# A change to a kernel

A Trainium2 kernel in Tile. Each change is traced through the code before it is run; then its result is given, and at the end why.

## The inputs

From the reference program:

~~~python
kernel_name = 'mk_sandwich_d1_jaxref_r8_e9f66d'
~~~

The reference program's inputs, by name, type and shape:

~~~text
L0_attn_x: float32 [1, 2048, 256]
L0_attn_wq_codes: float32 [256, 2048]
L0_attn_wq_scales: float32 [8, 2048]
L0_attn_bq: float32 [2048]
L0_attn_wk_codes: float32 [256, 2048]
L0_attn_wk_scales: float32 [8, 2048]
L0_attn_bk: float32 [2048]
L0_attn_wv_codes: float32 [256, 2048]
L0_attn_wv_scales: float32 [8, 2048]
L0_attn_bv: float32 [2048]
L0_attn_wo_codes: float32 [2048, 256]
L0_attn_wo_scales: float32 [64, 256]
L0_attn_bo: float32 [256]
L0_ffn_Wr: float32 [256, 8]
L0_ffn_Wg: float32 [8, 256, 176]
L0_ffn_Wu: float32 [8, 256, 176]
L0_ffn_Wd: float32 [8, 176, 256]
~~~

## The kernel

This version passes the check below.

~~~python
from contextlib import ExitStack
import concourse.bass as bass
import concourse.tile as tile
from concourse import bass_isa, mybir
from concourse.masks import make_identity
from concourse._compat import with_exitstack
F32 = mybir.dt.float32
F32R = mybir.dt.float32r
BF = mybir.dt.bfloat16
HP = mybir.dt.float16
I32 = mybir.dt.int32
U32 = mybir.dt.uint32
AF = mybir.ActivationFunctionType
ALU = mybir.AluOpType
AX = mybir.AxisListType
PSUM = bass.MemoryType.PSUM
DRAM = bass.MemoryType.DRAM
S = 2048
D = 256
NH = 16
F = NH * 128
NT = S // 128
E = 8
I = 176
EI = E * I
NCH = EI // 128
EPS = 1e-5
ISQ = 1.0 / 128.0 ** 0.5
XS = 1024.0
PS = 16384.0
@with_exitstack
def sandwich(
    ctx: ExitStack,
    tc: tile.TileContext,
    x: bass.AP,
    wq_codes: bass.AP,
    wq_scales: bass.AP,
    bq: bass.AP,
    wk_codes: bass.AP,
    wk_scales: bass.AP,
    bk: bass.AP,
    wv_codes: bass.AP,
    wv_scales: bass.AP,
    bv: bass.AP,
    wo_codes: bass.AP,
    wo_scales: bass.AP,
    bo: bass.AP,
    wr: bass.AP,
    wg: bass.AP,
    wu: bass.AP,
    wd: bass.AP,
    sel: bass.AP,
    out: bass.AP,
):
    nc = tc.nc
    const = ctx.enter_context(tc.tile_pool(name="const", bufs=1))
    dram = ctx.enter_context(tc.tile_pool(name="dram", bufs=1, space=DRAM))
    ot_d = [dram.tile([128, NH, 2, 512], HP, name=f"ot_d{b}") for b in range(4)]
    nhalf = const.tile([128, 4], F32)
    nc.gpsimd.memset(nhalf, -0.5)
    bqT = const.tile([128, NH], F32)
    bkT = const.tile([128, NH], F32)
    sig = const.tile([128, 4], F32)
    def rstd_of(mv, n, pool):
        v = pool.tile([128, n], F32, name="ln_v")
        nc.vector.tensor_scalar(v, mv[:, :, 1], EPS, None, ALU.add)
        r = pool.tile([128, n], F32, name="ln_r")
        nc.gpsimd.tensor_tensor(r, v, nhalf[:, :n], ALU.pow)
        return r
    small = ctx.enter_context(tc.tile_pool(name="small", bufs=4))
    attn_ctx = ExitStack()
    xpool = attn_ctx.enter_context(tc.tile_pool(name="xT", bufs=1))
    xnT = xpool.tile([128, NT, 4, 128], HP)
    wpool = attn_ctx.enter_context(tc.tile_pool(name="w", bufs=2))
    stage = attn_ctx.enter_context(tc.tile_pool(name="stage", bufs=1))
    def load_w(g, which, stage):
        codes, scales = {
            "q": (wq_codes, wq_scales),
            "k": (wk_codes, wk_scales),
            "v": (wv_codes, wv_scales),
        }[which]
        cols = bass.ts(g, 512)
        sc = stage.tile([128, 2, 512], F32, name="st_s")
        sv = scales.rearrange("(kc b) n -> b kc n", b=4)
        for b in range(4):
            nc.gpsimd.dma_start(
                out=sc[32 * b : 32 * b + 32],
                in_=sv[b : b + 1, :, cols].to_broadcast([32, 2, 512]),
            )
        cd = stage.tile([128, 2, 512], F32, name="st_c")
        nc.gpsimd.dma_start(
            out=cd, in_=codes.rearrange("(kc p) n -> p kc n", p=128)[:, :, cols]
        )
        if which == "v":
            nc.gpsimd.tensor_scalar(sc, sc, sig[:, 1:2], 1.0, ALU.mult, ALU.mult)
        else:
            nc.gpsimd.tensor_scalar(sc, sc, 1.0 / XS, 1.0, ALU.mult, ALU.mult)
        w = wpool.tile([128, 2, 512], BF, name="w" + which)
        nc.gpsimd.tensor_tensor(w, cd, sc, ALU.mult)
        return w
    W = {}
    def get_w(g, pool):
        if g < NH // 4 and g not in W:
            W[g] = {w: load_w(g, w, pool) for w in ("k", "q", "v")}
    psS = attn_ctx.enter_context(tc.tile_pool(name="psS", bufs=3, space=PSUM))
    psA = attn_ctx.enter_context(tc.tile_pool(name="psA", bufs=1, space=PSUM))
    kqv = attn_ctx.enter_context(tc.tile_pool(name="kqv", bufs=2))
    soft = attn_ctx.enter_context(tc.tile_pool(name="soft", bufs=2))
    with tc.tile_pool(name="start", bufs=2) as st:
        smax = st.tile([128, 128], F32, bufs=1)
        nc.scalar.dma_start(
            out=smax, in_=wv_scales.rearrange("b (c n) -> (b c) n", n=128)
        )
        xv = x.rearrange("b (c t p) d -> p (b c) t d", p=128, t=4)
        xts = []
        for c in range(4):
            xt = st.tile([128, 4, D], F32, name="xt")
            nc.sync.dma_start(out=xt, in_=xv[:, c])
            xts.append(xt)
            if c == 0:
                nc.scalar.dma_start(out=bqT, in_=bq.rearrange("(h p) -> p h", p=128))
                nc.scalar.dma_start(out=bkT, in_=bk.rearrange("(h p) -> p h", p=128))
                sm = st.tile([128, 4], F32, bufs=1)
                nc.vector.tensor_reduce(sm[:, 0:1], smax, AX.X, ALU.max)
                nc.vector.tensor_scalar(sm[:, 1:2], sm[:, 0:1], 1e-30, None, ALU.max)
                nc.gpsimd.partition_all_reduce(
                    sm[:, 2:3], sm[:, 1:2], 128, bass_isa.ReduceOp.max
                )
                nc.vector.tensor_scalar(
                    sm.bitcast(I32)[:, 3:4],
                    sm.bitcast(I32)[:, 2:3],
                    0x7F800000,
                    None,
                    ALU.bitwise_and,
                )
                nc.vector.tensor_scalar(
                    sig[:, 2:3], sm[:, 3:4], 0.125, None, ALU.mult
                )
                nc.vector.reciprocal(sig[:, 0:1], sig[:, 2:3])
                nc.vector.tensor_scalar(
                    sig[:, 1:2], sig[:, 0:1], 1.0 / XS, None, ALU.mult
                )
            mv = st.tile([128, 4, 2], F32, name="mv")
            for t in range(4):
                bs = st.tile([128, 6], F32, name="bs", bufs=4)
                nc.vector.bn_stats(bs, xt[:, t, :])
                nc.vector.bn_aggr(mv[:, t, :], bs)
            r = rstd_of(mv, 4, st)
            r2 = st.tile([128, 4], F32, name="r2")
            nc.vector.tensor_scalar(r2, r, XS, None, ALU.mult)
            xn = st.tile([128, 4, D], F32, name="xn")
            for t in range(4):
                nc.vector.tensor_scalar(
                    xn[:, t, :], xt[:, t, :], mv[:, t, 0:1], r2[:, t : t + 1],
                    ALU.subtract, ALU.mult,
                )
            xhl = st.tile([128, 4, 2, D], HP, name="xhl")
            nc.scalar.copy(xhl[:, :, 0, :], xn)
            nc.vector.tensor_tensor(xhl[:, :, 1, :], xn, xhl[:, :, 0, :], ALU.subtract)
            nc.sync.dma_start_transpose(
                out=xnT[:, 4 * c : 4 * c + 4].rearrange("p t j q -> p (t j) q"),
                in_=xhl.rearrange("p t l d -> p (t l d)"),
            )
        get_w(0, st)
    pt = attn_ctx.enter_context(tc.tile_pool(name="pt", bufs=2))
    K = {}
    Q = {}
    V = {}
    def proj_qk(which, h, b):
        w = W[h // 4][which]
        bias = (bqT if which == "q" else bkT)[:, h : h + 1]
        ps = psA.tile([128, 512], F32, name="pj")
        col = bass.ts(h % 4, 128)
        n = 0
        for kc in range(2):
            for hl in range(2):
                nc.tensor.matmul(
                    ps, w[:, kc, col], xnT[:, 4 * b : 4 * b + 4, hl * 2 + kc, :],
                    start=(n == 0), stop=(n == 3),
                )
                n += 1
        t = kqv.tile([128, 2, 512], F32R, name=which + "T", bufs=8 if which == "k" else 2)
        nc.scalar.activation(t[:, 0, :], ps, AF.Identity, bias=bias)
        nc.vector.scalar_tensor_tensor(
            t[:, 1, :], ps, bias, t[:, 0, :].bitcast(F32), ALU.add, ALU.subtract
        )
        (Q if which == "q" else K)[(h, b)] = t
    def proj_v(p, t0, n):
        w = W[p // 2]["v"]
        col = bass.ts(p % 2, 256)
        ps = psA.tile([128, 512], F32, name="pj")
        for j in range(n):
            i = 0
            for kc in range(2):
                for hl in range(2):
                    nc.tensor.matmul(
                        ps[:, bass.ts(j, 256)], xnT[:, t0 + j, hl * 2 + kc, :],
                        w[:, kc, col], start=(i == 0), stop=(i == 3),
                    )
                    i += 1
        if t0 % 4 == 0:
            V[(p, t0 // 4)] = kqv.tile([128, 2, 4, 256], HP, name="v", bufs=7)
        v = V[(p, t0 // 4)]
        sl = slice(t0 % 4, t0 % 4 + n)
        psv = ps[:, : n * 256].rearrange("p (t d) -> p t d", d=256)
        nc.scalar.copy(v[:, 0, sl, :], psv)
        nc.vector.tensor_tensor(v[:, 1, sl, :], psv, v[:, 0, sl, :], ALU.subtract)
    PT = {}
    def scores_half(h, t, half, m):
        q = Q[(h, t // 4)]
        qc = bass.ts(t % 4, 128)
        s = psS.tile([128, 2, 512], F32, name="s")
        for j in range(2):
            k = K[(h, 2 * half + j)]
            nc.tensor.matmul(s[:, j, :], q[:, 0, qc], k[:, 0, :], start=True, stop=False)
            nc.tensor.matmul(s[:, j, :], q[:, 0, qc], k[:, 1, :], start=False, stop=False)
        for j in range(2):
            k = K[(h, 2 * half + j)]
            nc.tensor.matmul(s[:, j, :], q[:, 1, qc], k[:, 0, :], start=False, stop=True)
        nc.vector.tensor_reduce(
            m[:, half : half + 1], s.rearrange("p a b -> p (a b)"), AX.X, ALU.max
        )
        return s
    def negmax(m):
        nc.vector.tensor_scalar(
            m[:, 2:3], m[:, 0:1], m[:, 1:2], -ISQ, ALU.max, ALU.mult
        )
    def softmax(h, t, ss, m):
        p = soft.tile([128, S], F32, name="p")
        for half in range(2):
            nc.scalar.activation(
                p[:, bass.ts(half, 1024)], ss[half].rearrange("p a b -> p (a b)"),
                AF.Exp, bias=m[:, 2:3], scale=ISQ, accum_out=m[:, 3 + half : 4 + half],
            )
        return p
    def high_part(h, t, m, p):
        nc.vector.tensor_scalar(
            m[:, 5:6], m[:, 3:4], m[:, 4:5], 1.0 / PS, ALU.add, ALU.mult
        )
        nc.vector.reciprocal(m[:, 6:7], m[:, 5:6])
        hl = soft.tile([128, 2, S], HP, name="hl")
        nc.scalar.activation(hl[:, 0, :], p, AF.Copy, scale=m[:, 6:7])
        if t % 4 == 0:
            PT[(h, t // 4)] = pt.tile([128, 4, 32, 128], HP, name="pt")
        nc.sync.dma_start_transpose(
            out=PT[(h, t // 4)][:, t % 4, 0:16, :], in_=hl[:, 0, :]
        )
        return hl
    def low_part(h, t, m, p, hl, half):
        c = bass.ts(half, 1024)
        nc.vector.scalar_tensor_tensor(
            hl[:, 1, c], p[:, c], m[:, 6:7], hl[:, 0, c], ALU.mult, ALU.subtract
        )
        if half == 1:
            nc.sync.dma_start_transpose(
                out=PT[(h, t // 4)][:, t % 4, 16:32, :], in_=hl[:, 1, :]
            )
    pvps = {}
    def pv_part(h, b, c0, c1):
        d = PT[(h, b)]
        if c0 == 0:
            pvps[(h, b)] = psA.tile([128, 512], F32, name="pv")
        ps = pvps[(h, b)]
        dc = bass.ts(h % 2, 128)
        for c in range(c0, c1):
            v = V[(h // 2, c // 4)]
            vh, vl = v[:, 0, c % 4, dc], v[:, 1, c % 4, dc]
            nc.tensor.matmul(ps, vh, d[:, :, c, :], start=(c == 0), stop=False)
            nc.tensor.matmul(ps, vh, d[:, :, 16 + c, :], start=False, stop=False)
            nc.tensor.matmul(ps, vl, d[:, :, c, :], start=False, stop=(c == 15))
        if c1 == 16:
            o = soft.tile([128, 2, 512], HP, name="o")
            nc.scalar.activation(o[:, 0, :], ps, AF.Copy, scale=1.0 / PS)
            nc.vector.scalar_tensor_tensor(
                o[:, 1, :], ps, 1.0 / PS, o[:, 0, :], ALU.mult, ALU.subtract
            )
            nc.gpsimd.dma_start(out=ot_d[b][:, h], in_=o)
    proj_qk("q", 0, 0)
    for b in range(4):
        proj_qk("k", 0, b)
    for u in range(2):
        proj_v(0, 2 * u, 2)
    FILL = {0: ("q", 0, 1), 2: ("k", 1, 0), 4: ("q", 0, 2), 6: ("k", 1, 1),
            8: ("q", 0, 3), 10: ("k", 1, 2), 12: ("q", 1, 0), 14: ("k", 1, 3)}
    LAG = 6
    NS = NH * NT
    prev = None
    for g in range(NS + LAG + 4):
        h, t = divmod(g, NT)
        pvb, pvq = divmod(g - LAG, 4)
        pvh, pvb = divmod(pvb, 4)
        do_pv = 0 <= g - LAG < NS
        ss = []
        if g < NS:
            m = small.tile([128, 8], F32, name="m")
            for half in range(2):
                ss.append(scores_half(h, t, half, m))
        if do_pv:
            pv_part(pvh, pvb, 4 * pvq, 4 * pvq + 4)
        if g < NS:
            negmax(m)
        if prev is not None:
            low_part(*prev, 0)
        if g < NS:
            p = softmax(h, t, ss, m)
            if t in FILL:
                kind, dh, b = FILL[t]
                if h + dh < NH:
                    proj_qk(kind, h + dh, b)
            if h == 0 and t < 6:
                proj_v(0, 4 + 2 * t, 2)
            elif h % 2 == 0 and t in (3, 5, 7, 8) and h > 0:
                proj_v(h // 2, 12 + (3, 5, 7, 8).index(t), 1)
            elif h % 2 == 0 and t in (9, 11, 13, 15) and h + 2 < NH:
                proj_v(h // 2 + 1, (t - 9) // 2, 1)
            elif h % 2 == 1 and t % 2 == 1 and h + 1 < NH:
                proj_v((h + 1) // 2, 4 + t // 2, 1)
        cur = None
        if g < NS:
            cur = (h, t, m, p, high_part(h, t, m, p))
        if prev is not None:
            low_part(*prev, 1)
        prev = cur
        if g < NS:
            if t == 8 and h % 4 == 0:
                get_w(h // 4 + 1, stage)
    attn_ctx.close()
    tw = ctx.enter_context(tc.tile_pool(name="tw", bufs=1))
    ident = tw.tile([128, 128], F32)
    make_identity(nc, ident)
    ident_h = tw.tile([128, 128], HP)
    nc.vector.tensor_copy(ident_h, ident)
    iota8 = tw.tile([128, 8], F32)
    nc.gpsimd.iota(iota8, [[1, 8]], base=0, channel_multiplier=0,
                   allow_small_or_imprecise_dtypes=True)
    crow = tw.tile([128, D], F32)
    wo = tw.tile([128, NH, D], BF)
    gw = tw.tile([128, 2, 2, EI], F32R)
    uw = tw.tile([128, 2, 2, EI], F32R)
    dw = tw.tile([128, 2, NCH, D], F32R)
    rw = tw.tile([128, 2, 2, E], F32R)
    selt = tw.tile([16, EI], HP)
    x1 = tw.tile([128, NT, D], F32)
    nc.scalar.dma_start(out=selt, in_=sel)
    p_gu = ctx.enter_context(tc.tile_pool(name="p_gu", bufs=2, space=PSUM))
    p_c = ctx.enter_context(tc.tile_pool(name="p_c", bufs=1, space=PSUM))
    p_d = ctx.enter_context(tc.tile_pool(name="p_d", bufs=1, space=PSUM))
    p_t = ctx.enter_context(tc.tile_pool(name="p_t", bufs=1, space=PSUM))
    with tc.tile_pool(name="tw0", bufs=1) as t0:
        scb = t0.tile([128, NH, D], F32)
        cdo = t0.tile([128, NH, D], F32)
        so = wo_scales.rearrange("(h b) n -> b h n", b=4)
        for b in range(4):
            nc.scalar.dma_start(
                out=scb[32 * b : 32 * b + 32],
                in_=so[b : b + 1].to_broadcast([32, NH, D]),
            )
        nc.sync.dma_start(out=cdo, in_=wo_codes.rearrange("(h p) n -> p h n", p=128))
        for hh in range(4):
            sl = slice(4 * hh, 4 * hh + 4)
            nc.vector.tensor_tensor(wo[:, sl], cdo[:, sl], scb[:, sl], ALU.mult)
        bvT = t0.tile([128, NH], F32)
        nc.scalar.dma_start(out=bvT, in_=bv.rearrange("(h p) -> p h", p=128))
        bob = t0.tile([128, D], F32)
        nc.scalar.dma_start(out=bob, in_=bo.partition_broadcast(128))
        bv3 = t0.tile([128, NH, 3], BF)
        res = t0.tile([128, 2, NH], F32)
        nc.vector.tensor_copy(bv3[:, :, 0], bvT)
        nc.vector.tensor_tensor(res[:, 0], bvT, bv3[:, :, 0], ALU.subtract)
        nc.vector.tensor_copy(bv3[:, :, 1], res[:, 0])
        nc.vector.tensor_tensor(res[:, 1], res[:, 0], bv3[:, :, 1], ALU.subtract)
        nc.vector.tensor_copy(bv3[:, :, 2], res[:, 1])
        pb = p_t.tile([128, 512], F32, name="tp")
        for h in range(NH):
            nc.tensor.matmul(
                pb[:3, :D], bv3[:, h, :], wo[:, h, :], start=(h == 0), stop=(h == NH - 1)
            )
        b3 = t0.tile([3, D], F32)
        nc.vector.tensor_copy(b3, pb[:3, :D])
        one3 = t0.tile([3, 128], F32)
        nc.gpsimd.memset(one3, 1.0)
        pb2 = p_t.tile([128, 512], F32, name="tp")
        nc.tensor.matmul(pb2[:, :D], one3, b3, start=True, stop=True)
        nc.vector.tensor_tensor(crow, pb2[:, :D], bob, ALU.add)
    with tc.tile_pool(name="tw1", bufs=1) as t1:
        for src, dst in ((wg, gw), (wu, uw)):
            stg = t1.tile([128, 2, EI], F32, name="stg")
            for kc in range(2):
                nc.scalar.dma_start(
                    out=stg[:, kc].rearrange("p (e i) -> p e i", e=E),
                    in_=src.rearrange("e (kc p) i -> kc p e i", p=128)[kc],
                )
                nc.scalar.copy(dst[:, 0, kc], stg[:, kc])
                nc.vector.tensor_tensor(
                    dst[:, 1, kc], stg[:, kc], dst[:, 0, kc].bitcast(F32), ALU.subtract
                )
        stg = t1.tile([128, NCH, D], F32, name="stg")
        nc.scalar.dma_start(
            out=stg, in_=wd.rearrange("e i d -> (e i) d").rearrange("(c p) d -> p c d", p=128)
        )
        nc.scalar.copy(dw[:, 0], stg)
        nc.vector.tensor_tensor(dw[:, 1], stg, dw[:, 0].bitcast(F32), ALU.subtract)
        rst = t1.tile([128, 2, E], F32)
        nc.scalar.dma_start(out=rst, in_=wr.rearrange("(kc p) e -> p kc e", p=128))
        nc.vector.tensor_copy(rw[:, 0], rst)
        nc.vector.tensor_tensor(rw[:, 1], rst, rw[:, 0].bitcast(F32), ALU.subtract)
    tp = ctx.enter_context(tc.tile_pool(name="tp", bufs=2))
    hpool = ctx.enter_context(tc.tile_pool(name="hp", bufs=3))
    XT = {}
    CT = {}
    def out_proj(b):
        oin = []
        for j in range(4):
            oi = tp.tile([128, 4, 2, 512], HP, name="oi", bufs=4)
            nc.sync.dma_start(out=oi, in_=ot_d[b][:, 4 * j : 4 * j + 4])
            oin.append(oi)
        xt = tp.tile([128, 4, D], F32, name="xt")
        nc.sync.dma_start(
            out=xt, in_=x.rearrange("b (c t p) d -> p (b c) t d", p=128, t=4)[:, b]
        )
        at = tp.tile([128, 4, D], F32, name="at", bufs=1)
        mv = tp.tile([128, 4, 2], F32, name="mv")
        for t in range(4):
            ps = p_t.tile([128, 512], F32, name="tp")
            n = 0
            for h in range(NH):
                for hl in range(2):
                    nc.tensor.matmul(
                        ps[:, :D], oin[h // 4][:, h % 4, hl, bass.ts(t, 128)], wo[:, h, :],
                        start=(n == 0), stop=(n == 2 * NH - 1),
                    )
                    n += 1
            nc.vector.scalar_tensor_tensor(
                at[:, t, :], ps[:, :D], sig[:, 2:3], crow, ALU.mult, ALU.add
            )
            bs = tp.tile([128, 6], F32, name="bs", bufs=4)
            nc.vector.bn_stats(bs, at[:, t, :])
            nc.vector.bn_aggr(mv[:, t, :], bs)
        r = rstd_of(mv, 4, tp)
        mv2 = tp.tile([128, 4, 2], F32, name="mv2")
        for t in range(4):
            x1t = x1[:, 4 * b + t, :]
            nc.vector.tensor_scalar(
                at[:, t, :], at[:, t, :], mv[:, t, 0:1], r[:, t : t + 1],
                ALU.subtract, ALU.mult,
            )
            nc.vector.tensor_tensor(x1t, at[:, t, :], xt[:, t, :], ALU.add)
            bs = tp.tile([128, 6], F32, name="bs", bufs=4)
            nc.vector.bn_stats(bs, x1t)
            nc.vector.bn_aggr(mv2[:, t, :], bs)
        r2 = rstd_of(mv2, 4, tp)
        xn = tp.tile([128, 4, D], F32, name="xn2", bufs=1)
        xT = tp.tile([128, 2, 2, 512], F32R, name="xT")
        for t in range(4):
            nc.vector.tensor_scalar(
                xn[:, t, :], x1[:, 4 * b + t, :], mv2[:, t, 0:1], r2[:, t : t + 1],
                ALU.subtract, ALU.mult,
            )
        for kc in range(2):
            ps = p_t.tile([128, 512], F32, name="tp")
            for t in range(4):
                nc.tensor.transpose(ps[:, bass.ts(t, 128)], xn[:, t, bass.ts(kc, 128)], ident)
            nc.scalar.copy(xT[:, 0, kc], ps)
            nc.vector.tensor_tensor(
                xT[:, 1, kc], ps, xT[:, 0, kc].bitcast(F32), ALU.subtract
            )
        XT[b] = xT
        ps = p_t.tile([128, 512], F32, name="tp")
        for t in range(4):
            n = 0
            tc_ = bass.ts(t, 128)
            for kc in range(2):
                for a, w in ((0, 0), (0, 1), (1, 0)):
                    nc.tensor.matmul(
                        ps[:, 8 * t : 8 * t + 8], xT[:, a, kc, tc_], rw[:, w, kc, :],
                        start=(n == 0), stop=(n == 5),
                    )
                    n += 1
        lg = tp.tile([128, 4, 8], F32, name="lg")
        nc.vector.tensor_copy(lg, ps[:, :32].rearrange("p (t e) -> p t e", e=8))
        mx = tp.tile([128, 4, 8], F32, name="mx")
        ix = tp.tile([128, 4, 8], U32, name="ix")
        for t in range(4):
            nc.vector.max(mx[:, t, :], lg[:, t, :])
            nc.vector.max_index(ix[:, t, :], mx[:, t, :], lg[:, t, :])
        ixf = tp.tile([128, 4, 2], F32, name="ixf")
        nc.vector.tensor_copy(ixf, ix[:, :, 0:2])
        w12 = tp.tile([128, 4, 2], F32, name="w12")
        d12 = tp.tile([128, 4, 2], F32, name="d12")
        nc.vector.tensor_tensor(d12[:, :, 0], mx[:, :, 0], mx[:, :, 1], ALU.subtract)
        nc.vector.tensor_tensor(d12[:, :, 1], mx[:, :, 1], mx[:, :, 0], ALU.subtract)
        nc.scalar.activation(w12, d12, AF.Sigmoid)
        cw = tp.tile([128, 4, 2, 8], F32, name="cw")
        chl = tp.tile([128, 4, 16], HP, name="chl")
        for t in range(4):
            for j in range(2):
                nc.vector.tensor_scalar(
                    cw[:, t, j, :], iota8, ixf[:, t, j : j + 1], w12[:, t, j : j + 1],
                    ALU.is_equal, ALU.mult,
                )
        c32 = tp.tile([128, 4, 8], F32, name="c32")
        nc.vector.tensor_tensor(c32, cw[:, :, 0, :], cw[:, :, 1, :], ALU.add)
        nc.vector.tensor_scalar(c32, c32, 4096.0, None, ALU.mult)
        nc.vector.tensor_copy(chl[:, :, 0:8], c32)
        nc.vector.tensor_tensor(chl[:, :, 8:16], c32, chl[:, :, 0:8], ALU.subtract)
        pc = p_t.tile([16, 512], HP, name="tp")
        for t in range(4):
            nc.tensor.transpose(pc[:, bass.ts(t, 128)], chl[:, t, :], ident_h)
        cT = tp.tile([16, 512], HP, name="cT")
        nc.vector.tensor_copy(cT, pc)
        CT[b] = cT
    def ffn(b, mid):
        xT, cT = XT[b], CT[b]
        dps = p_d.tile([128, 4, D], F32, name="dps")
        hs = {}
        def down(c):
            hh = hs.pop(c)
            for t in range(4):
                tc_ = bass.ts(t, 128)
                nc.tensor.matmul(dps[:, t, :], hh[:, 0, tc_], dw[:, 0, c], start=(c == 0 and t % 2 == 0), stop=False)
                nc.tensor.matmul(dps[:, t, :], hh[:, 0, tc_], dw[:, 1, c], start=False, stop=False)
                nc.tensor.matmul(dps[:, t, :], hh[:, 1, tc_], dw[:, 0, c], start=False, stop=(c == NCH - 1 and t % 2 == 1))
        for c in range(NCH):
            cs = bass.ts(c, 128)
            pss = []
            for nm, w in (("g", gw), ("u", uw)):
                ps = p_gu.tile([128, 512], F32, name=nm)
                n = 0
                for kc in range(2):
                    for a, wl in ((0, 0), (1, 0), (0, 1)):
                        nc.tensor.matmul(
                            ps, w[:, wl, kc, cs], xT[:, a, kc, :],
                            start=(n == 0), stop=(n == 5),
                        )
                        n += 1
                pss.append(ps)
            pc = p_c.tile([128, 512], F32, name="c")
            nc.tensor.matmul(pc, selt[:, cs], cT, start=True, stop=True)
            sg = hpool.tile([128, 512], F32, name="sg")
            nc.scalar.activation(sg, pss[0], AF.Sigmoid)
            cu = hpool.tile([128, 512], F32, name="cu")
            nc.scalar.copy(cu, pc)
            nc.vector.tensor_tensor(sg, sg, pss[0], ALU.mult)
            nc.vector.tensor_tensor(cu, cu, pss[1], ALU.mult)
            nc.vector.tensor_tensor(sg, sg, cu, ALU.mult)
            hh = hpool.tile([128, 2, 512], F32R, name="hh")
            nc.scalar.copy(hh[:, 0], sg)
            nc.vector.tensor_tensor(hh[:, 1], sg, hh[:, 0].bitcast(F32), ALU.subtract)
            hs[c] = hh
            if c == 4 and mid is not None:
                mid()
            if c >= 2:
                down(c - 2)
        down(NCH - 2)
        down(NCH - 1)
        y = tp.tile([128, 4, D], F32, name="y")
        nc.scalar.copy(y, dps)
        mv = tp.tile([128, 4, 2], F32, name="mv")
        for t in range(4):
            bs = tp.tile([128, 6], F32, name="bs", bufs=4)
            nc.vector.bn_stats(bs, y[:, t, :])
            nc.vector.bn_aggr(mv[:, t, :], bs)
        r = rstd_of(mv, 4, tp)
        for t in range(4):
            nc.vector.tensor_scalar(
                y[:, t, :], y[:, t, :], mv[:, t, 0:1], r[:, t : t + 1],
                ALU.subtract, ALU.mult,
            )
        nc.vector.tensor_tensor(y, y, x1[:, 4 * b : 4 * b + 4, :], ALU.add)
        nc.sync.dma_start(
            out=out.rearrange("b (c t p) d -> p (b c) t d", p=128, t=4)[:, b], in_=y
        )
    out_proj(0)
    out_proj(1)
    for b in range(4):
        ffn(b, (lambda b=b: out_proj(b + 2)) if b < 2 else None)
_INS = [
    "L0_attn_x", "L0_attn_wq_codes", "L0_attn_wq_scales", "L0_attn_bq",
    "L0_attn_wk_codes", "L0_attn_wk_scales", "L0_attn_bk",
    "L0_attn_wv_codes", "L0_attn_wv_scales", "L0_attn_bv",
    "L0_attn_wo_codes", "L0_attn_wo_scales", "L0_attn_bo",
    "L0_ffn_Wr", "L0_ffn_Wg", "L0_ffn_Wu", "L0_ffn_Wd",
]
def kernel(**inputs):
    import numpy as np
    import concourse.bacc as bacc
    from concourse.bass_utils import run_bass_kernel_spmd
    nc = bacc.Bacc("TRN2", target_bir_lowering=False, num_devices=1)
    arrays, args = {}, []
    def add(name, a):
        a = np.ascontiguousarray(a)
        arrays[name] = a
        args.append(
            nc.dram_tensor(name, a.shape, mybir.dt.from_np(a.dtype), kind="ExternalInput").ap()
        )
    for name in _INS:
        add(f"in_{name}", inputs[name])
    sel = np.zeros((16, EI), np.float16)
    for e in range(E):
        sel[e, e * I : (e + 1) * I] = 2.0 ** -12
        sel[8 + e, e * I : (e + 1) * I] = 2.0 ** -12
    add("const_sel", sel)
    args.append(nc.dram_tensor("out_0", (1, S, D), F32, kind="ExternalOutput").ap())
    with tile.TileContext(nc) as tc:
        sandwich(tc, *args)
    r = run_bass_kernel_spmd(nc, [arrays], core_ids=[0])
    return r.results[0]["out_0"]
~~~

## The check

Each version is built for the chip and then run in the instruction-level simulator with its race detector on. The run must end, and the outputs must be finite and agree with the reference within bounds. A version can fail by a data race, a semaphore race, a deadlock, NaN or inf, wrong values, a read of memory that it has not written, or a refusal by the build. The simulator fills memory that was never written with NaN and refuses most reads of bytes that still belong to an earlier tile. Tile gives a tile its slot at its first write; tiles of one tag take their slots in the order in which the code first writes them, while other ready work may be reordered; a deadlock over slots is found when the kernel is built.

## Change 1, to the kernel above

~~~diff
--- before.py
+++ after.py
@@ -450,7 +450,7 @@
             nc.vector.bn_aggr(mv2[:, t, :], bs)
         r2 = rstd_of(mv2, 4, tp)
         xn = tp.tile([128, 4, D], F32, name="xn2", bufs=1)
-        xT = tp.tile([128, 2, 2, 512], F32R, name="xT")
+        xT = tp.tile([128, 2, 2, 512], F32R, name="xT", bufs=3)
         for t in range(4):
             nc.vector.tensor_scalar(
                 xn[:, t, :], x1[:, 4 * b + t, :], mv2[:, t, 0:1], r2[:, t : t + 1],
@@ -506,7 +506,7 @@
         pc = p_t.tile([16, 512], HP, name="tp")
         for t in range(4):
             nc.tensor.transpose(pc[:, bass.ts(t, 128)], chl[:, t, :], ident_h)
-        cT = tp.tile([16, 512], HP, name="cT")
+        cT = tp.tile([16, 512], HP, name="cT", bufs=3)
         nc.vector.tensor_copy(cT, pc)
         CT[b] = cT
     def ffn(b, mid):
@@ -602,6 +602,7 @@
     add("const_sel", sel)
     args.append(nc.dram_tensor("out_0", (1, S, D), F32, kind="ExternalOutput").ap())
     with tile.TileContext(nc) as tc:
-        sandwich(tc, *args)
+        with tc.manual_schedule():
+            sandwich(tc, *args)
     r = run_bass_kernel_spmd(nc, [arrays], core_ids=[0])
     return r.results[0]["out_0"]
~~~

### Trace

1. The diff, hunk by hunk.
   - Tag `xT` in pool `tp` goes from 2 slots to 3, at 2·2·512·4 = 8192 B per partition each.
   - Tag `cT` goes from 2 slots to 3, at 1024 B each.
   - `sandwich(tc, *args)` now runs under `tc.manual_schedule()`. This touches the order of every instruction and so every tag's slot turnover; no shape, index or PSUM bank changes.

2. Space in the tail phase, in bytes.
   - `const` 192 and `small` 128.
   - `tw`: 1824 + 8192 (`wo`) + 3·22528 (`gw`, `uw`, `dw`) + 128 + 2816 + 16384 = 96928.
   - `tp`: `oi` 32768, `xt` 8192, `at` 4096, `xn2` 4096, `xT` 24576, `cT` 3072, `y` 8192, small tags 2368, giving 87360.
   - `hp`: 3·8192 = 24576.
   - The total is 209184. The Trainium skill's SBUF page gives about 208 KiB usable, so about 3,600 B remain and the growth fits.

3. Are three `xT`/`cT` slots enough in code order? `out_proj(0)` and `out_proj(1)` fill two. `ffn(0)` calls `mid()` at c = 4, writing `XT[2]` while c = 5..10 still read `XT[0]`, so three are live. `ffn(1)` writes `XT[3]` into the slot of `XT[0]`, whose reads ended with `ffn(0)`. `cT` has the same lifetimes. Two slots would have jammed here; three close it.

4. Other tail tags in code order. `hh` at chunk c needs chunk c-3 gone; `down(c - 3)` ran in the previous trip, so three slots hold. Each `tp` PSUM tile is evacuated before the next one is written. `dps` is copied to `y` before the next `ffn`. `oi` has four slots, all read before the next `out_proj`. These hold.

5. Attention tags in code order.
   - `s`: three slots, two per step, released by the step's Exp.
   - `p` and `hl`: step g+2 writes after `low_part(*prev, 1)` of step g, issued at g+1.
   - `qT`: the write at t = 4 replaces block 0, last scored at t = 3.
   - `kT`: eight slots cover two heads.
   - `v`: the eighth tile, `V[(1,3)]`, is written at g = 35; `V[(0,0)]` is last read at g = 6+16+12 = 34.
   - `pv`: one slot, evacuated at 4n+9 and rewritten at 4n+10.
   - `wk`, `wq`, `wv`: group 2 loads at h = 4, after group 0's last projection.

6. Is `pt`, with `bufs=2`, also safe in code order? Block n is created when `t % 4 == 0`, at g = 4n, by the transpose in `high_part`. Its readers are `pv_part(pvh, pvb, 4 * pvq, 4 * pvq + 4)` with `LAG = 6`, at g = 4n+6 to 4n+9.
   - Block 0: written from g = 0, read at g = 6, 7, 8, 9.
   - Block 1: written from g = 4, read at g = 10 to 13.
   - Block 2: first written at g = 8 and needs the slot of block 0. The `pv_part` at g = 9, chunks 12..15, still reads block 0.
   Three blocks are live at g = 8 against two slots. A middle block repeats it: n = 20 is read until g = 89, and block 22 is written at g = 88.

7. Does this close a cycle? The reordering scheduler of the passing version could hold back the transpose while TensorE work of g = 9 went ahead. Under a strict code order, the first write of `PT[(0, 2)]` precedes the read that frees its slot, so the release can never be placed.
   If only each engine's own order were kept, the sync queue could wait while PE ran the g = 9 scores and `pv_part`; those need Exp of g = 8 and earlier transposes, not the stalled one. That reading would run. The body of `manual_schedule` is not printed.

8. Data, semaphores and arithmetic: every operand is unchanged, dependencies remain tracked, and `ot_d` is still written before `out_proj` reads it. No race or wrong value appears.

9. Weighing: space closes, and the `xT`/`cT` overlap closes with three slots. What remains is `pt`, one step short of two-slot turnover from g = 8 onward. Under global code order this is certain and met first, at build time; under per-engine order it is only a stall. The forecast is a slot deadlock, with real doubt about the order kept.

Verdict before the run: it deadlocks (chance of passing: 42 in 100).

### Result

The version passed the check.

## Why change 1 passed

A near version deadlocked:

~~~text
DeadlockException: Deadlock detected!
Tile cT_14264 (needed by I-14265, InstTensorCopy from kernel.py::510) is waiting for a slot of tag 'cT' (without tag= or offset=, a tile's tag is its name) of pool 'tp' (bufs=2); all of that tag's slots are held by cT_13559, cT_13834.
Tile g_14354 (needed by I-14355, InstMatmult from kernel.py::531) is waiting for a slot of tag 'g' (without tag= or offset=, a tile's tag is its name) of pool 'p_gu' (bufs=2); all of that tag's slots are held by g_14278, g_14316.
If the tiles on a line above must be live at the same time, raise bufs= for their tag or give some of them another tag.
  line 604, in kernel: with tile.TileContext(nc) as tc:
~~~

From that version to this one:

~~~diff
--- before.py
+++ after.py
@@ -507,5 +507,5 @@
         for t in range(4):
             nc.tensor.transpose(pc[:, bass.ts(t, 128)], chl[:, t, :], ident_h)
-        cT = tp.tile([16, 512], HP, name="cT")
+        cT = tp.tile([16, 512], HP, name="cT", bufs=3)
         nc.vector.tensor_copy(cT, pc)
         CT[b] = cT
~~~

The tightest place is `mid()` at `c == 4` in `ffn(0)`. There `out_proj(2)` writes the third `cT` through `nc.vector.tensor_copy(cT, pc)`, while chunks 5 to 10 must still read `CT[0]` and `CT[1]` is unused. Three tiles are live, and `bufs=3` gives each a slot; `xT` has the same lifetimes and also three.

The near version had two `cT` slots. Its message shows the copy waiting on `cT_13559` and `cT_13834`, and `g_14354` waiting on `g_14278` and `g_14316`. Those two are likely chunks 5 and 6, whose `nc.vector.tensor_tensor(sg, sg, pss[0], ALU.mult)` comes after the copy in Vector order. TensorE then stops at chunk 7's `g`, so chunks 7 to 10 never read `CT[0]`, and its slot is never freed.

The deciding rule, from the message and the code: when each engine keeps its written order, a slot's release must not sit behind the write that waits for it. In the kernel before the change two slots sufficed, likely because the scheduler could run the remaining `ffn(0)` work before that copy.

`pt` only stalls: its write is on sync, while the freeing `pv_part` at g = 9 is on TensorE and needs nothing behind it. The simulator pass does not settle a chip run; none was made.

The trace in hindsight. Step 6 counts `pt` correctly: at g = 8 block 2 wants block 0's slot, whose last reads come at g = 9. Step 7 also found the harmless reading, then left it open, and step 9 preferred a global code order.

That global order was assumed without support. Engines run separate instruction streams, so the question is what stands behind the stalled `nc.sync.dma_start_transpose`. The printed code answers it. The g = 9 `pv_part` reads block 0, whose last low transpose was issued at g = 4. The g = 9 scores need only the g = 8 Exp. `hl` for g = 8 waits on g = 6's low transpose, issued at g = 7, ahead of the stall. So TensorE reaches the release.

The near message, available only afterwards, agrees: TensorE had reached a later `g` while Vector still waited at the `cT` copy.

Step 3 was right about the three live tiles. The space total recounts to 209184 B once small tiles are rounded up to 32 B.

To carry over. When a change fixes the instruction order, list for each tag the write that waits for a slot and the reads that free it. It jams if those reads depend, directly or through other engines' queues, on the waiting write or on work behind it in its own queue, and merely stalls if they do not.
